# A change to a kernel

A Trainium2 kernel in raw Bass. Each change is traced through the code before it is run; then its result is given, and at the end why.

## The inputs

The reference program's inputs, by name, type and shape:

~~~text
L0_attn_a_x: float32 [16, 256, 128]
L0_attn_a_Wq: float32 [128, 128]
L0_attn_a_bq: float32 [128]
L0_attn_a_Wk: float32 [128, 128]
L0_attn_a_bk: float32 [128]
L0_attn_a_Wv: float32 [128, 128]
L0_attn_a_bv: float32 [128]
L0_attn_a_Wo: float32 [128, 128]
L0_attn_a_bo: float32 [128]
L0_attn_a_rw: float32 [16, 8, 64]
L0_attn_b_Wq: float32 [128, 128]
L0_attn_b_bq: float32 [128]
L0_attn_b_Wk: float32 [128, 128]
L0_attn_b_bk: float32 [128]
L0_attn_b_Wv: float32 [128, 128]
L0_attn_b_bv: float32 [128]
L0_attn_b_Wo: float32 [128, 128]
L0_attn_b_bo: float32 [128]
L0_ffn_wqkv: float32 [2, 128, 1536]
L0_ffn_q_scale: float32 [2, 64]
L0_ffn_k_scale: float32 [2, 64]
L0_ffn_wo: float32 [2, 512, 128]
L0_ffn_ln_g: float32 [2, 128]
L0_ffn_ln_b: float32 [2, 128]
L0_ffn_w1: float32 [2, 128, 682]
L0_ffn_b1: float32 [2, 682]
L0_ffn_w2: float32 [2, 341, 128]
L0_ffn_b2: float32 [2, 128]
~~~

## The kernel

This version passes the check below. Parts that the changes do not touch are left out, as marked.

~~~python
from contextlib import ExitStack, contextmanager
import numpy as np
import concourse.bass as bass
from concourse import mybir
F32 = mybir.dt.float32
F32R = mybir.dt.float32r
BF16 = mybir.dt.bfloat16
ACT = mybir.ActivationFunctionType
ALU = mybir.AluOpType
AX = mybir.AxisListType
P = 128
SEQS, SEQ, DIM = 16, 256, 128
TOK = SEQS * SEQ
PAIR = 2 * SEQ
PAIRS = TOK // PAIR
DEPTH = 2
HEADS, DH, WINDOW = 8, 64, 64
INNER = HEADS * DH
CHUNKS = INNER // P
HID = int(DIM * 4 * 2 / 3)
HID_CHUNKS = [(0, P), (P, P), (2 * P, HID - 2 * P)]
EPS_LN = 1e-5
MASKED = -1e30
SS_SCALE = 2.0 ** 40
SS_BIAS = 2.0 ** -64
NORM_MIN = 1e-24
def rotary_tables():
    half = np.arange(0, DH, 2, dtype=np.float64)
    freq = 1.0 / 10000.0 ** (half / DH)
    t = np.arange(SEQ, dtype=np.float64)
    ang = t[:, None] * freq[None]
    base = (half + 0.4 * DH) / (1.4 * DH)
    scale = base[None] ** ((t - SEQ // 2) / (WINDOW // 2))[:, None]
    two = lambda a: np.concatenate([a, a], 1)
    cos, sin, scale = two(np.cos(ang)), two(np.sin(ang)), two(scale)
    sign = np.where(np.arange(DH) < DH // 2, -1.0, 1.0)[None]
    qk_scale = 8.0
    tabs = np.stack([cos * scale * qk_scale, sign * sin * scale * qk_scale, cos / scale, sign * sin / scale], 1)
    return np.ascontiguousarray(tabs.reshape(2, P, 4, DH).transpose(1, 0, 2, 3)).astype(np.float32)
def window_masks():
    i = np.arange(P)[:, None]
    j = np.arange(P)[None]
    m0 = i - j
    m1 = WINDOW + i % WINDOW - j
    return np.concatenate([np.where((d >= 0) & (d <= WINDOW), 0.0, MASKED) for d in (m0, m1)], 1)
def constants():
    return {
        "c_rot": rotary_tables(),
        "c_mask": window_masks().astype(np.float32),
        "c_ident": np.eye(P, dtype=np.float32),
        "c_cent": (np.eye(P) - 1.0 / DIM).astype(np.float32),
        "c_hm": (np.arange(P)[:, None] // A_F == np.arange(16)[None] // A_DK).astype(np.float32),
        "c_mean": np.full((P, P), 1.0 / DIM, np.float32),
        "c_sel": np.stack([np.arange(P)[:, None] // 16 + 8 * h == np.arange(P)[None] // 8 for h in range(2)], 1).astype(np.float32),
        "c_dm": (np.arange(P)[:, None] % 16 == np.arange(16)[None]).astype(np.float32),
    }
def load_block(nc, K):
    with nc.Block() as block:
        @block.sync
        def _(sp):
# ... lines 61 to 69 stand in the diff
            pool.memset(K.ssb[:], SS_BIAS)
            pool.memset(K.mhalf[:], -0.5)
# ... lines 72 to 78 stand in the diff
                    pe.wait_ge(K.s.xt_out, j - 1)
                for q in range(4):
                    mm = pe.transpose(K.proj[j % 2][:, q * P:(q + 1) * P], K.tok[:, 4 * j + q, :], K.ident[:])
# ... lines 82 to 89 stand in the diff
                dve.tensor_copy(K.X[:, j * PAIR:(j + 1) * PAIR], K.proj[j % 2][:]).then_inc(K.s.xt_out, 1)
def store_block(nc, K):
    with nc.Block() as block:
        @block.vector
        def _(dve):
            for j in range(PAIRS):
                sl = slice(j * PAIR, (j + 1) * PAIR)
                dve.tensor_tensor(K.X[:, sl], K.X[:, sl], K.Y[:, sl], ALU.add).then_inc(K.s.fin_sum, 1)
            for j in range(PAIRS):
                dve.wait_ge(K.s.fin_t, j + 1)
                dve.tensor_copy(K.tok[:, 4 * j:4 * j + 4, :], K.proj[j % 2][:].rearrange("p (q c) -> p q c", c=P)).then_inc(K.s.fin_out, 1)
        @block.tensor
        def _(pe):
            for j in range(PAIRS):
                pe.wait_ge(K.s.fin_sum, j + 1)
                if j >= 2:
                    pe.wait_ge(K.s.fin_out, j - 1)
                for q in range(4):
                    t0 = j * PAIR + q * P
                    mm = pe.transpose(K.proj[j % 2][:, q * P:(q + 1) * P], K.X[:, t0:t0 + P], K.ident[:])
                mm.then_inc(K.s.fin_t, 1)
        @block.sync
        def _(sp):
            out = K.out.rearrange("b (u p) c -> p (b u) c", p=P)
            for j in range(PAIRS):
                sp.wait_ge(K.s.fin_out, j + 1)
                sp.dma_start(out[:, 4 * j:4 * j + 4, :], K.tok[:, 4 * j:4 * j + 4, :]).then_inc(K.s.stored, 16)
            sp.wait_ge(K.s.stored, 16 * PAIRS)
def norm_block(nc, K, n, add_y=False, split=False, layer=None):
    S = K.s
    cent = (K.pt[0], K.pt[1], K.sc[0], K.sc[1])
    var = (K.ss, K.ob)
    pair = lambda p: slice(p * PAIR, (p + 1) * PAIR)
    with nc.Block() as block:
        if layer is not None:
            @block.sync
            def _(sp):
                load_attention_weights(sp, K, layer)
        @block.gpsimd
        def _(pool):
            if add_y:
                for p in range(PAIRS):
                    pool.tensor_tensor(K.X[:, pair(p)], K.X[:, pair(p)], K.Y[:, pair(p)], ALU.add).then_inc(S.ln_add, 1)
            if layer is not None:
                pool.memset(K.hs, 0.0)
                split_attention_weights(pool, K, layer)
        @block.tensor
        def _(pe):
            def centre(p):
                if add_y:
                    pe.wait_ge(S.ln_add, p + 1)
                if p >= 4:
                    pe.wait_ge(S.ln_nrm, PAIRS * n + p - 3)
                pe.matmul(cent[p % 4][:], K.cent_w[:], K.X[:, pair(p)], start=True, stop=True).then_inc(S.ln_cent, 1)
            def variance(p):
                pe.wait_ge(S.ln_sq, PAIRS * n + p + 1)
                if p >= 2:
                    pe.wait_ge(S.ln_log, PAIRS * n + p - 1)
                pe.matmul(var[p % 2][:], K.mean_w[:], K.lnq[:, p % 2], start=True, stop=True).then_inc(S.ln_var, 1)
            centre(0)
            centre(1)
            for p in range(PAIRS):
                if p + 2 < PAIRS:
                    centre(p + 2)
                variance(p)
        @block.scalar
        def _(act):
            act.preload_act_table_set("natural_log_exp_and_others")
            def square(p):
                act.wait_ge(S.ln_cent, PAIRS * n + p + 1)
                if p >= 2:
                    act.wait_ge(S.ln_var, PAIRS * n + p - 1)
                act.activation(K.lnq[:, p % 2], cent[p % 4][:], ACT.Square).then_inc(S.ln_sq, 1)
            def inverse_root(p):
                act.wait_ge(S.ln_var, PAIRS * n + p + 1)
                act.activation(K.lnl[:, p % 2], var[p % 2][:], ACT.Ln, bias=K.eps[:]).then_inc(S.ln_log, 1)
                act.wait_ge(S.ln_log, PAIRS * n + p + 1)
                if p >= 2:
                    act.wait_ge(S.ln_nrm, PAIRS * n + p - 1)
                act.activation(K.lnr[:, p % 2], K.lnl[:, p % 2], ACT.Exp, scale=-0.5).then_inc(S.ln_rstd, 1)
# ... lines 170 to 200 left out
def split_attention_weights(pool, K, n):
# ... lines 202 to 206 left out
    pool.tensor_tensor(K.tab[:], K.rot, K.cols[:].unsqueeze(1).broadcast_to([P, 2, 4, DH]), ALU.mult)
# ... lines 208 to 231 left out
tokens = lambda t: slice(t * P, (t + 1) * P)
# ... lines 233 to 265 left out
def times_cos(dve, K, n, j, w, banks):
# ... lines 267 to 270 left out
    return dve.tensor_tensor(heads(K.m1[:, r, w]), heads(banks[w][:]),
                             K.tab[:, t % 2, 2 * w].unsqueeze(1).broadcast_to([P, HEADS, DH]), ALU.mult)
def times_sin(dve, K, n, j, w, banks):
# ... lines 274 to 277 left out
    return dve.tensor_tensor(halves(K.m2[:, r, w]), halves(banks[w][:])[:, :, ::-1],
                             K.tab[:, t % 2, 2 * w + 1].rearrange("p (a d) -> p a d", a=2).unsqueeze(1).broadcast_to(
# ... lines 280 to 296 left out
    S = K.s
    dve.wait_ge((S.f_h0, S.f_h1)[q % 2], 16 * PAIRS * n + 32 * (q // 2 + 1))
    if q >= 2:
        dve.wait_ge(S.f_v, TILES * n + 4 * (q - 1))
    dve.tensor_copy(K.hhi[:, q % 2], K.hs[:, q % 2]).then_inc(S.f_hi, 1)
def squares(act, K, n, j, banks):
    S = K.s
    for w in range(2):
        act.wait_ge(S.f_q, 2 * TILES * n + 2 * j + w + 1)
        if w == 0 and j >= 1:
            act.wait_ge(S.f_ss, TILES * n + j)
        act.activation(K.sq[:, w], banks[w][:], ACT.Square).then_inc(S.f_sq, 1)
def keep_values(act, K, n, m, bank):
    S = K.s
    q, t = divmod(m, 4)
    act.wait_ge(S.f_v, TILES * n + m + 1)
    if q >= 2 and t == 0:
        act.wait_ge(S.f_pv, TILES * n + 4 * (q - 1))
    act.copy(K.v[:, q % 2, slot(t)], bank[:]).then_inc(S.f_ve, 1)
def keep_queries(act, K, n, j, bank):
    S = K.s
    q, t = divmod(j, 4)
    act.wait_ge(S.f_ttq, TILES * n + j + 1)
    if q >= 2 and t == 0:
        act.wait_ge(S.f_sc, 2 * TILES * n + 8 * (q - 1))
    act.copy(K.qT[:, q % 2, :, tokens(t)], blocks(bank[:])).then_inc(S.f_tq, 1)
def sums(pool, K, n, j):
    S, r = K.s, j % 2
    for w in range(2):
        pool.wait_ge(S.f_m, 2 * TILES * n + 2 * j + w + 1)
        if j >= 2:
            pool.wait_ge((S.f_ttq, S.f_ttk)[w], TILES * n + j - 1)
        pool.tensor_tensor(K.sm[:, r, w], K.m1[:, r, w], K.m2[:, r, w], ALU.add).then_inc(S.f_sum, 1)
def scale(pool, K, n, j):
    S, r = K.s, j % 2
    for w in (1, 0):
        pool.wait_ge(S.f_sum, 2 * TILES * n + 2 * j + w + 1)
        pool.wait_ge(S.f_rn, TILES * n + j + 1)
        pool.tensor_tensor(heads(K.sm[:, r, w]), heads(K.sm[:, r, w]),
                           K.rnt[:, r, w * HEADS:(w + 1) * HEADS].unsqueeze(2).broadcast_to([P, HEADS, DH]),
                           ALU.mult).then_inc(S.f_scl, 1)
def low_parts(pool, K, n, q):
    S = K.s
    pool.wait_ge(S.f_hi, PAIRS * n + q + 1)
    pool.tensor_tensor(K.hlo[:, q % 2], K.hs[:, q % 2], K.hhi[:, q % 2].bitcast(F32), ALU.subtract).then_inc(S.f_lo, 1)
def attention_block(nc, K, n):
    S = K.s
    pt = K.pt
    begin = 0 if n % DEPTH else FIRST
    with nc.Block() as block:
        @block.sync
        def _(sp):
            def middle_values(q):
                b = q % 2
                for s in range(2):
                    sp.wait_ge(S.f_ve, TILES * n + 4 * q + 2 * s + 2)
                    sp.dma_start(K.v[0:64, b, 3 * s + 1], K.v[64:128, b, 3 * s]).then_inc((S.f_vm0, S.f_vm1)[b], 16)
                    sp.dma_start(K.v[64:128, b, 3 * s + 1], K.v[0:64, b, 3 * s + 2]).then_inc((S.f_vm0, S.f_vm1)[b], 16)
            if begin < 0:
                load_shifted(sp, K, n, 0)
                load_shifted(sp, K, n, 1)
            load_mlp_weights(sp, K, n)
            for q in range(PAIRS):
                if q + 2 < PAIRS:
                    load_shifted(sp, K, n, q + 2)
                middle_values(q)
        @block.tensor
        def _(pe):
            def values(m, i):
                if i >= 2:
                    pe.wait_ge(S.f_ot, TILES * n + i - 1)
                elif m >= 1:
                    pe.wait_ge(S.f_ve, TILES * n + m)
                split_product(pe, K, K.ob[:], m // 4, m % 4, 2).then_inc(S.f_v, 1)
            def scores(i):
                p, c = divmod(i, 4)
                b = p % 2
                if c == 0:
                    pe.wait_ge(S.f_tq, TILES * n + 4 * (p + 1))
                    pe.wait_ge(S.f_tk, TILES * n + 4 * (p + 1))
# ... lines 377 to 384 stand in the diff
                        keys = slice(first, s * SEQ + (w + 1) * WINDOW)
                        rows = slice(s * SEQ + w * WINDOW, s * SEQ + (w + 1) * WINDOW)
                        at = s * SEQ + w // 2 * P
                        for e in range(2):
                            r = slice(e * DH, (e + 1) * DH)
                            mm = pe.matmul(K.sc[e][w % 2 * 64:w % 2 * 64 + 64, at:at + keys.stop - keys.start],
                                           K.qT[r, b, c, rows], K.kT[r, b, c, keys], start=False, stop=(s == 1 and w >= 2))
                            if s == 1 and w == 2:
                                mm.then_inc(S.f_sc, 1)
            def turn_probabilities(i):
                for e in range(2):
                    pe.wait_ge(S.f_pn, 2 * TILES * n + 2 * i + e + 1)
                    pe.wait_ge((S.f_tq, S.f_tk)[e], TILES * n + min(i + LEAD, TILES))
                    for k in range(4):
                        mm = pe.transpose(pt[e][:, tokens(k)], K.prob[:, i % 2, e, k], K.ident[:])
                    mm.then_inc(S.f_pt, 1)
            def attend(i):
                p, c = divmod(i, 4)
                b, r = p % 2, i % 2
                if c == 0:
                    pe.wait_ge((S.f_vm0, S.f_vm1)[b], 32 * PAIRS * n + 64 * (p // 2 + 1))
                pe.wait_ge(S.f_p0, TILES * n + i + 1)
                pe.wait_ge(S.f_p1, TILES * n + i + 1)
                pe.wait_ge(S.f_ve, TILES * n + min(i + 5, TILES))
                if i + 5 > TILES:
                    pe.wait_ge(S.f_ot, TILES * n + i)
                for s in range(2):
                    for k, (q0, q1) in enumerate(((0, P), (P, P + 64), (P + 64, SEQ))):
                        for e in range(2):
                            hc = slice((2 * c + e) * DH, (2 * c + e + 1) * DH)
                            blk = 2 * s + min(k, 1)
                            q = slice(0, P) if k == 0 else slice((k - 1) * 64, k * 64)
                            mm = pe.matmul(K.ob[e * DH:(e + 1) * DH, s * SEQ + q0:s * SEQ + q1],
                                           K.v[:, b, 3 * s + k, hc], K.ptb[:, r, e, blk, q], start=True, stop=True)
                mm.then_inc(S.f_pv, 1)
            def turn_tile(i, j, w):
                if i >= 1:
                    pe.wait_ge((S.f_p0, S.f_p1)[w], TILES * n + i)
                elif j >= 1:
                    pe.wait_ge((S.f_tq, S.f_tk)[w], TILES * n + j)
                transposes(pe, K, n, j, w, pt[w])
            def project(i):
                p, c = divmod(i, 4)
                pe.wait_ge(S.f_ot, TILES * n + i + 1)
                if c == 0 and p >= 1:
                    pe.wait_ge(S.f_y, PAIRS * n + p)
                pe.matmul(K.ss[:], K.wo[:, c], K.ot[:, c], start=(c == 0), stop=(c == CHUNKS - 1)).then_inc(S.f_wo, 1)
            for i in range(begin, LAST):
                if 0 <= i + LEAD < TILES:
                    query_key(pe, K, n, i + LEAD, K.proj)
                if 0 <= i < TILES:
                    scores(i)
                if 0 <= i + 3 < TILES:
                    values(i + 3, i)
                if 1 <= i <= TILES:
                    turn_probabilities(i - 1)
                if 2 <= i:
                    project(i - 2)
                if 0 <= i + LEAD - 1 < TILES:
                    turn_tile(i, i + LEAD - 1, 1)
                if 1 <= i <= TILES:
                    attend(i - 1)
                if 0 <= i + LEAD - 1 < TILES:
                    turn_tile(i, i + LEAD - 1, 0)
        @block.vector
        def _(dve):
            def maxima(i):
                for e in range(2):
                    dve.wait_ge(S.f_sc, 2 * TILES * n + 2 * i + e + 1)
                    dve.tensor_reduce(K.nmax[:, e], blocks(K.sc[e][:]), AX.X, ALU.max, negate=True).then_inc(S.f_mx, 1)
            def keep_probabilities(i):
                dve.wait_ge(S.f_pt, 2 * TILES * n + 2 * i + 1)
                if i >= 2:
                    dve.wait_ge(S.f_pv, TILES * n + i - 1)
                dve.tensor_copy(K.ptb[:, i % 2, 0], blocks(pt[0][:])).then_inc(S.f_p0, 1)
            def inverses(i):
                dve.wait_ge(S.f_ex, 2 * TILES * n + 2 * i + 2)
                dve.reciprocal(K.rden[:, i % 2], K.den[:, i % 2]).then_inc(S.f_rd, 1)
            def residual(p):
                sl = slice(p * PAIR, (p + 1) * PAIR)
# ... lines 465 to 490 left out
        def _(act):
            act.preload_act_table_set("natural_log_exp_and_others")
            def exponentials(i):
                r = i % 2
                for e in range(2):
# ... lines 496 to 498 left out
                    for k in range(4):
                        ins = act.activation(K.prob[:, r, e, k], K.sc[e][:, tokens(k)], ACT.Exp,
# ... lines 501 to 536 left out
        def _(pool):
            def normalise(i):
                r = i % 2
                for e in range(2):
                    pool.wait_ge(S.f_rd, TILES * n + i + 1)
                    pool.tensor_tensor(K.prob[:, r, e], K.prob[:, r, e], K.rden[:, r, e].unsqueeze(2).broadcast_to([P, 4, P]),
# ... lines 543 to 558 left out
def mlp_block(nc, K, n):
# ... lines 560 to 562 left out
    cent = (K.pt[0], K.pt[1], K.sc[0], K.sc[1])
    var = (K.ss, K.ob)
    pair = lambda p: slice(p * PAIR, (p + 1) * PAIR)
    with nc.Block() as block:
# ... lines 567 to 579 left out
        def _(pool):
            pool.memset(K.shifted[64:128].rearrange("p (s t) -> p s t", t=SEQ)[:, :, 0:1], 0.0).then_inc(S.g_z, 1)
            if (n + 1) % DEPTH:
# ... lines 583 to 585 left out
                for j in range(LEAD):
# ... lines 587 to 590 left out
                    pool.tensor_tensor(K.rnt[:, j % 2], K.ssc[:], K.mhalf[:].broadcast_to([P, 2 * HEADS]), ALU.pow).then_inc(S.f_rn, 1)
# ... lines 592 to 594 left out
        def _(pe):
# ... lines 596 to 609 left out
            def up(x):
# ... lines 611 to 615 left out
                for side in (1, 0):
                    bank = (K.proj if side else K.sc)[x % 2]
# ... lines 618 to 710 left out
        def _(dve):
# ... lines 712 to 724 left out
            def gate(x):
# ... lines 726 to 731 left out
                dve.scalar_tensor_tensor(K.u[0:hn, x % 2], K.sc[x % 2][0:hn, :], K.colb[0:hn, 2 * m:2 * m + 1],
# ... lines 733 to 770 left out
def linear_attention_block(nc, K, A):
    S = K.s
    d = K.d
    maps = (K.proj[0], K.proj[1], K.sc[0], K.sc[1])
# ... lines 775 to 799 left out
    with nc.Block() as block:
        @block.tensor
        def _(pe):
# ... lines 803 to 806 left out
            def query_key(g, w):
                sl = slice(g * PAIR, (g + 1) * PAIR)
# ... lines 809 to 813 left out
            def values(g):
                pe.wait_ge(S.a_qk, 2 * g + 2)
                for t in range(4):
                    ts = slice(g * PAIR + t * P, g * PAIR + (t + 1) * P)
                    mm = split_product(proj[:, t * P:(t + 1) * P], (K.HI[:, ts], K.LO[:, ts]), (A.w_hi[:, 2], A.w_lo[:, 2]))
                mm.then_inc(S.a_q, 1)
            def feature_maps(g, x):
# ... lines 821 to 824 left out
                def key(kk, u):
                    r = slice(32 * (2 * jp + kk), 32 * (2 * jp + kk + 1))
# ... lines 827 to 832 left out
                for kk in range(2):
                    r = slice(32 * (2 - 2 * jp + kk), 32 * (2 - 2 * jp + kk + 1))
# ... lines 835 to 948 left out
        def _(pool):
            for g in range(PAIRS):
                for x in range(4):
                    a, jp = divmod(x, 2)
                    for kk in range(2):
# ... lines 954 to 956 left out
                        pool.tensor_tensor(part, part, A.eps[:].unsqueeze(2).broadcast_to([P, 2, 256]), ALU.add).then_inc(S.a_ke, 1)
        @block.vector
        def _(dve):
            def keep_values(g):
# ... lines 961 to 963 left out
                dve.tensor_tensor(A.v[:, g % 2, :, :, 0:16], proj[:].rearrange("p (t m d) -> p t m d", t=4, d=16),
                                  A.bv[:].rearrange("p (m d) -> p m d", d=16).unsqueeze(1).broadcast_to([P, 4, A_M, 16]),
# ... lines 966 to 977 left out
            def select(g):
# ... lines 979 to 981 left out
                for r in range(2):
                    ins = dve.tensor_tensor(A.k2[:, :, r, :, 16 * r:16 * r + 16],
                                            kvt[:].rearrange("p (s r c d) -> p s r c d", s=2, r=2, d=16)[:, :, r],
                                            A.hm[:].unsqueeze(1).unsqueeze(1).broadcast_to([P, 2, A_M, 16]), ALU.mult)
# ... lines 986 to 991 left out
            def residual(g):
                sl = slice(g * PAIR, (g + 1) * PAIR)
# ... lines 994 to 1027 left out
def column_attention_block(nc, K, B):
    S = K.s
    d = K.d
    score_banks = (K.proj[0], K.proj[1], K.sc[0], K.sc[1])
# ... lines 1032 to 1061 left out
    bank = lambda g, j: score_banks[j] if g == 0 else K.ob
    with nc.Block() as block:
        @block.sync
        def _(sp):
# ... lines 1066 to 1073 left out
            def load(q):
# ... lines 1075 to 1078 left out
                for r in range(B_ROWS):
                    for tile, at, parts in ((B.ks, 0, (2, 4)), (B.qs, 0, (0, 2)), (B.ks, 2, (2, 4)), (B.qs, 2, (1, 2)), (B.qs, 3, (0, 1))):
                        rows = slice(r * B_STEP + at * B_DH, r * B_STEP + (at + parts[1] - parts[0]) * B_DH)
# ... lines 1082 to 1119 left out
        def _(pe):
            def product(g, j):
                sl = slice(g * PAIR, (g + 1) * PAIR)
# ... lines 1123 to 1127 left out
            def scores(q, G, h):
# ... lines 1129 to 1133 left out
                for n, c in enumerate(B_HALVES[h]):
                    r, at = c // B_PER, c % B_PER * 4 + G
                    rows = slice(r * B_STEP, r * B_STEP + 4 * B_DH)
# ... lines 1137 to 1193 left out
        def _(dve):
# ... lines 1195 to 1218 left out
            def widen(q):
# ... lines 1220 to 1222 left out
                for ah in range(2):
                    src = K.pt[0][:, ah * P:(ah + 1) * P].rearrange("p (c k) -> p c k", k=32)[:, :, 0:4]
                    ins = dve.tensor_tensor(B.z[:, ah].rearrange("p (c k t) -> p c k t", c=4, k=4),
                                            src.unsqueeze(3).broadcast_to([P, 4, 4, B_T]),
                                            B.dm[:].unsqueeze(1).unsqueeze(1).broadcast_to([P, 4, 4, B_T]), ALU.mult)
# ... lines 1228 to 1234 left out
            def residual(q):
                sl = slice(q * SEQ, (q + 1) * SEQ)
# ... lines 1237 to 1276 left out
class Semaphores:
    def __init__(self, new):
        self.const_in = new("const_in")
# ... lines 1280 to 1394 left out
def ffn(nc, K, rep):
    with ExitStack() as ctx:
        def sb(name, shape, dt=F32):
            return ctx.enter_context(nc.sbuf_tensor(f"ffn{rep}_" + name, shape, dt))
        K.wqkv_hi = sb("wqkv_hi", [P, 3, INNER], F32R)
        K.wqkv_lo = sb("wqkv_lo", [P, 3, INNER], F32R)
        K.w1_hi = sb("w1_hi", [P, 6 * P], F32R)[:, 0:2 * HID]
        K.w1_lo = sb("w1_lo", [P, 6 * P], F32R)[:, 0:2 * HID]
        K.wo = sb("wo", [P, CHUNKS, P])
        K.w2 = sb("w2", [P, 3, P])
        K.colb = sb("colb", [P, 6])
        K.cols = sb("cols", [P, 4, DH])
        K.tab = sb("tab", [P, 2, 4, DH])
        K.hhi = sb("hhi", [P, 2, PAIR], F32R)
        K.hlo = sb("hlo", [P, 2, PAIR], F32R)
        K.v = sb("v", [P, 2, 6, INNER])
        K.ss16 = sb("ss16", [P, 2 * HEADS])
        K.ssc = sb("ssc", [P, 2 * HEADS])
        K.lss = sb("lss", [P, 2 * HEADS])
        K.rnt = sb("rnt", [P, 2, 2 * HEADS])
        K.nmax = sb("nmax", [P, 2, 4])
        K.den = sb("den", [P, 2, 2, 4])
        K.rden = sb("rden", [P, 2, 2, 4])
        K.prob = sb("prob", [P, 2, 2, 4, P])
        K.ptb = sb("ptb", [P, 2, 2, 4, P])
        K.ot = sb("ot", [P, CHUNKS, PAIR])
        K.m1, K.m2, K.sm = K.pa, K.pb, K.rsum
        K.sq, K.hs = K.rn[:, 0], K.rn[:, 1]
        K.qT = sb("qT", [P, 2, CHUNKS, PAIR])
        K.kT = sb("kT", [P, 2, CHUNKS, PAIR])
        K.normed, K.shifted = (x[:].rearrange("p b c t -> p (b c t)") for x in (K.qT, K.kT))
        K.stage = K.v[:].rearrange("p a b c -> p (a b c)")
        K.rot = K.stage[:, 3 * INNER:4 * INNER].rearrange("p (a b d) -> p a b d", a=2, b=4)
        K.stage1 = sb("stage1", [P, 2 * HID])
        K.ghi = sb("ghi", [P, 2, PAIR], F32R)
        K.glo = sb("glo", [P, 2, PAIR], F32R)
        K.gl, K.u = (x[:, 0].rearrange("p e k j -> p e (k j)") for x in (K.prob, K.ptb))
        n = rep * DEPTH
        norm_block(nc, K, 2 * rep + 1, layer=n)
        for l in range(DEPTH):
            attention_block(nc, K, n + l)
            mlp_block(nc, K, n + l)
def linear_attention(nc, K):
    with ExitStack() as ctx:
        def sb(name, shape, dt=F32):
            return ctx.enter_context(nc.sbuf_tensor("linear_" + name, shape, dt))
        A = Bag()
        A.w = sb("w", [P, 4, P])
        A.b = sb("b", [P, 3])
        A.eps = sb("eps", [P, 1])
        A.bv = sb("bv", [P, P])
        A.hm = sb("hm", [P, 16])
        A.bd = sb("bd", [P, 4 * A_F])
        A.w_hi = sb("w_hi", [P, 3, P], F32R)
        A.w_lo = sb("w_lo", [P, 3, P], F32R)
        A.q = sb("q", [P, 2, PAIR])
        A.k = sb("k", [P, 2, PAIR])
        A.v = sb("v", [P, 2, 4, A_M, 32])
        A.kp = sb("kp", [P, 4, A_HEADS * A_F])
        A.qp = sb("qp", [P, 2, A_M, PAIR])
        A.kvs = sb("kvs", [P, PAIR])
        A.k2 = sb("k2", [P, 2, 2, A_M, 32])
        A.lnd = sb("lnd", [P, PAIR])
        A.rd = sb("rd", [P, PAIR])
        A.on = sb("on", [P, PAIR])
        linear_attention_block(nc, K, A)
def column_attention(nc, K):
    with ExitStack() as ctx:
        def sb(name, shape, dt=F32):
            return ctx.enter_context(nc.sbuf_tensor("column_" + name, shape, dt))
        B = Bag()
        B.w = sb("w", [P, 4, P])
        B.b = sb("b", [P, 4])
        B.bs = sb("bs", [P, 2])
        B.w_hi = sb("w_hi", [P, 3, P], F32R)
        B.w_lo = sb("w_lo", [P, 3, P], F32R)
        B.full = sb("full", [P, 2, PAIR])
        B.hi = sb("hi", [P, 2, PAIR], F32R)
        B.lo = sb("lo", [P, 2, PAIR], F32R)
        B.qs = sb("qs", [P, 2, B_G, B_RUN], F32R)
        B.ks = sb("ks", [P, 2, B_G, B_RUN], F32R)
        B.kh = sb("kh", [P, 2, B_RUN // B_T, SEQ], F32R)
        B.E = sb("E", [P, 8, 2, SEQ])
        B.nm = sb("nm", [P, 8, 2])
        B.dn = sb("dn", [P, 8, 2])
        B.rd = sb("rd", [P, 4, 4, 2, 4])
        B.r = sb("r", [P, SEQ])
        B.z = sb("z", [P, 2, SEQ])
        B.sel = sb("sel", [P, 2, P])
        B.dm = sb("dm", [P, B_T])
        B.o = sb("o", [P, SEQ])
        B.scr = nc.dram_tensor("qk_parts", [SEQS, B_ROWS, 4, B_DH, B_G, B_RUN], F32, kind="Internal").ap()
        column_attention_block(nc, K, B)
@contextmanager
def split_parts(nc, K, stage):
    with nc.sbuf_tensor(stage + "_HI", [P, TOK], F32R) as K.HI, nc.sbuf_tensor(stage + "_LO", [P, TOK], F32R) as K.LO:
        yield
def build(nc, d, out):
    with ExitStack() as ctx:
        K = Bag()
        K.d, K.out = d, out
        K.s = Semaphores(lambda name: ctx.enter_context(nc.semaphore(name)))
        def sb(name, shape, dt=F32):
            return ctx.enter_context(nc.sbuf_tensor(name, shape, dt))
        def ps(name):
            return ctx.enter_context(nc.psum_tensor(name, [P, 512], F32))
        K.X = sb("X", [P, TOK])
        K.Y = sb("Y", [P, TOK])
# ... lines 1503 to 1509 stand in the diff
        K.ssb = sb("ssb", [P, 1])
        K.mhalf = sb("mhalf", [P, 1])
        K.rsb = sb("rsb", [P, 1])
        K.colp = sb("colp", [P, 3])
        K.rn = sb("rn", [P, 2, 2, PAIR])
        K.pa = sb("pa", [P, 2, 2, PAIR])
        K.pb = sb("pb", [P, 2, 2, PAIR])
        K.rsum = sb("rsum", [P, 2, 2, PAIR])
        K.lnq, K.lnl, K.lnr, K.lnf = K.pb[:, 0], K.pb[:, 1], K.rsum[:, 0], K.rsum[:, 1]
        K.proj = [ps("proj0"), ps("proj1")]
        K.sc = [ps("sc0"), ps("sc1")]
        K.pt = [ps("pt0"), ps("pt1")]
        K.ss, K.ob = ps("ss"), ps("ob")
        load_block(nc, K)
        with split_parts(nc, K, "linear"):
            K.split_n = 0
            norm_block(nc, K, 0, split=True)
            linear_attention(nc, K)
        ffn(nc, K, 0)
        with split_parts(nc, K, "column"):
            K.split_n = 1
            norm_block(nc, K, 2, add_y=True, split=True)
            column_attention(nc, K)
        ffn(nc, K, 1)
        store_block(nc, K)
OUT_SHAPE = (SEQS, SEQ, DIM)
def kernel(**inputs):
    import concourse.bacc as bacc
    from concourse.bass_utils import run_bass_kernel_spmd
    nc = bacc.Bacc("TRN2", target_bir_lowering=False, num_devices=1)
    arrays = {k: np.ascontiguousarray(v) for k, v in inputs.items()} | constants()
    d = {k: nc.dram_tensor(k, a.shape, mybir.dt.from_np(a.dtype), kind="ExternalInput").ap() for k, a in arrays.items()}
    out = nc.dram_tensor("out", OUT_SHAPE, F32, kind="ExternalOutput").ap()
    build(nc, d, out)
    r = run_bass_kernel_spmd(nc, [arrays], core_ids=[0])
    return r.results[0]["out"]
~~~

## The check

Each version is built for the chip and then run in the instruction-level simulator with its race detector on. The run must end, and the outputs must be finite and agree with the reference within bounds. A version can fail by a data race, a semaphore race, a deadlock, NaN or inf, wrong values, a read of memory that it has not written, or a refusal by the build. The simulator fills memory that was never written with NaN and refuses most reads of bytes that still belong to an earlier tile. The race detector takes semaphore waits and drains, with what follows from them, as order. Queue order serves between TensorE's matmuls and transposes, except in the row-tile case below; on another engine it does not order a compute instruction's write after an earlier compute instruction's read, whatever the distance. It also counts as data races, when nothing orders them, two engines on one PSUM bank and 32-partition quadrant, reads included; two matmuls from different row tiles of one tiling mode into one bank and quadrant; and two Pool instructions in which different Q7 cores both read or both write the same 16 partitions, the cores being counted from each operand's start partition. A wait on an engine's compute instruction covers its earlier compute instructions. Most reads of SBUF or PSUM bytes last written under another tensor's name are refused, padding included.

## Change 1, to the kernel above

~~~diff
--- before.py
+++ after.py
@@ -61,9 +61,11 @@
             sp.dma_start(K.ident[:], K.d["c_ident"]).then_inc(K.s.const_in, 16)
             sp.dma_start(K.tok[:], K.d["L0_attn_a_x"].rearrange("b (u p) c -> p (b u) c", p=P)).then_inc(K.s.x_in, 16)
             sp.dma_start(K.rsum[:, 0, 0, 0:2 * P], K.d["c_mask"]).then_inc(K.s.const_in, 16)
+            for r in range(2):
+                sp.dma_start(K.rsum[64 * r:64 * r + 64, 0, 0, 2 * P:4 * P], K.d["c_mask"][64 - 64 * r:128 - 64 * r]).then_inc(K.s.const_in, 16)
             sp.dma_start(K.mean_w[:], K.d["c_mean"]).then_inc(K.s.const_in, 16)
             sp.dma_start(K.cent_w[:], K.d["c_cent"]).then_inc(K.s.const_in, 16)
-            sp.wait_ge(K.s.const_in, 16 * 4)
+            sp.wait_ge(K.s.const_in, 16 * 6)
         @block.gpsimd
         def _(pool):
             pool.memset(K.eps[:], EPS_LN)
@@ -72,7 +74,7 @@
             pool.memset(K.rsb[:], float(20.0 * np.log(2.0)))
         @block.tensor
         def _(pe):
-            pe.wait_ge(K.s.const_in, 16 * 4)
+            pe.wait_ge(K.s.const_in, 16 * 6)
             pe.wait_ge(K.s.x_in, 16)
             for j in range(PAIRS):
                 if j >= 2:
@@ -82,8 +84,8 @@
                 mm.then_inc(K.s.xt_done, 1)
         @block.vector
         def _(dve):
-            dve.wait_ge(K.s.const_in, 16 * 4)
-            dve.tensor_copy(K.mask[:], K.rsum[:, 0, 0, 0:2 * P])
+            dve.wait_ge(K.s.const_in, 16 * 6)
+            dve.tensor_copy(K.mask[:], K.rsum[:, 0, 0].rearrange("p (x k) -> p x k", x=2))
             dve.tensor_copy(K.identb[:], K.ident[:])
             for j in range(PAIRS):
                 dve.wait_ge(K.s.xt_done, j + 1)
@@ -377,8 +379,10 @@
                 for e in range(2):
                     if i >= 1:
                         pe.wait_ge(S.f_ex, 2 * TILES * n + 2 * (i - 1) + e + 1)
-                    pe.matmul(K.sc[e][:].rearrange("p (s k) -> p s k", s=2), K.identb[:],
-                              K.mask[:].unsqueeze(1).broadcast_to([P, 2, 2 * P]), start=True, stop=False)
+                    for g in range(2):
+                        r = slice(64 * e, 64 * e + 64)
+                        pe.matmul(K.sc[e][64 * g:64 * g + 64].rearrange("p (s k) -> p s k", s=2), K.identb[r, r],
+                                  K.mask[r, g ^ e].unsqueeze(1).broadcast_to([64, 2, 2 * P]), start=True, stop=False)
                 for s in range(2):
                     for w in (1, 0, 3, 2):
                         first = s * SEQ + max(0, w - 1) * WINDOW
@@ -1503,7 +1507,7 @@
         K.tok = K.Y[:].rearrange("p (j c) -> p j c", c=P)
         K.ident = sb("ident", [P, P])
         K.identb = sb("identb", [P, P], BF16)
-        K.mask = sb("mask", [P, 2 * P], BF16)
+        K.mask = sb("mask", [P, 2, 2 * P], BF16)
         K.mean_w = sb("mean_w", [P, P])
         K.cent_w = sb("cent_w", [P, P])
         K.eps = sb("eps", [P, 1])
~~~

### Trace

1. The hunks, in order.
- Load, sync queue: two more DMAs of `c_mask` into `K.rsum[.., 0, 0, 2P:4P]`. `const_in` now gets six increments of 16, and the queue's final wait becomes 96.
- Load, tensor queue: wait 64 to 96.
- Load, vector queue: wait 64 to 96. The mask copy now has shape [128, 2, 256].
- `scores`: one 128x128 mask matmul per head bank `K.sc[e]` becomes two of 64 rows by 64 columns, reading `K.identb[r, r]` and `K.mask[r, g ^ e]`.
- Allocation: `K.mask` grows from [P, 256] to [P, 2, 256] BF16.

2. DMA count and shapes. The increments on `const_in` are for ident, the first mask, two shifted masks, mean and cent. That is 6 x 16 = 96, matching all three waits. The token load uses `x_in`. The old constant 4 agrees with ident, mask, mean and cent. The waits ask for the full sum of every DMA on the semaphore, so completion out of order cannot satisfy one early; the Trainium skill's DMA page says an intermediate value does not tell which bytes have landed, but 96 is the final value.
For r=0 the destination is partitions 0-63, columns 256-511, and the source rows are `[64:128]`. For r=1 it is partitions 64-127 from rows `[0:64]`. Each side is [64, 256]. `rsum` has PAIR = 512 in its last dimension, so column 511 is the last legal one. The first mask DMA writes columns 0-255, so the three destinations are disjoint.

3. Does the vector copy read something unwritten? `K.rsum[:, 0, 0].rearrange("p (x k) -> p x k", x=2)` covers columns 0-511 on 128 partitions. Columns 0-255 come from the first DMA, and 256-511 from the two halves. All bytes are written under the name `rsum`, and the copy follows `dve.wait_ge(K.s.const_in, 16 * 6)`. Output and input are both [128, 2, 256], and the FP32 to BF16 cast is on VectorE in SBUF. Later, `K.lnr` aliases `rsum[:, 0]`; its first writer is in `norm_block`, a separate Block after load. The copy has no increment of its own, exactly like the neighbouring `identb` copy, but later copies on the same engine increment `xt_out`, and the consumers are several blocks on. Closed.

4. Are the mask values in the right place? `c_mask` rows belong to output partitions. x=0 holds row p at partition p. x=1 holds row p+64 at p < 64 and row p-64 at p >= 64.
- e=0, g=0: r = 0..63, x=0, rows 0-63 into output partitions 0-63.
- e=0, g=1: r = 0..63, x=1, rows 64-127 into output partitions 64-127.
- e=1, g=0: r = 64..127, x=1, rows 0-63 into 0-63.
- e=1, g=1: r = 64..127, x=0, rows 64-127 into 64-127.
`identb[r, r]` is a diagonal 64x64 block of the identity, so the product is the mask rows unchanged. All four give rows 64g..64g+63 at partitions 64g..64g+63, as the full identity product did.

5. Operand legality. Stationary is [64, 64] BF16 and moving is [64, 2, 256] BF16 with a zero step in the middle; both start at partition 64e. Output is [64, 2, 256] FP32, 512 columns in one bank, starting at partition 64g. The tile position follows from the start partitions 0 or 64, and the contraction lengths agree at 64. The following score matmuls already take `K.qT[r, ...]` at rows 64e and write partitions 64*(w%2), so the same four positions are in use. The local `r` is reassigned in the score loop before use there; `g` collides with nothing printed in `scores`.

6. Do two row tiles meet in one bank? The danger is a matmul from rows 0-63 and one from rows 64-127 into the same bank and quadrant. The mask for `sc[0]` uses rows 0-63 for both g; the scores into `sc[0]` use r = 0..63. Everything for `sc[1]` uses rows 64-127. The swapped x=1 copy is what keeps the row tile tied to e when g differs. Had g picked the rows, the mask for e=0, g=1 would have come from row tile 64 while the scores came from row tile 0. As written, each bank sees a single row tile, and queue order serves between its mask and its scores.

7. Accumulation bits. `start=True` at g=0 clears the bank on quadrants 0 and 1; g=1 clears quadrants 2 and 3, since the Trainium skill's PSUM page gives the zero region as the bank times the quadrants written. Is a mask already laid in the other half lost? No: the two regions are disjoint, and both are written before the first score of that bank. Each mask covers all 512 columns, so every `start=False` score finds its bit set and adds. For w in (1, 0, 3, 2) the outputs alternate halves; the stop at s=1 falls on w=3 for the upper half and w=2 for the lower, so each of the new groups gets its stop.

8. Reuse of the banks over the loop. At i=0 there is no wait, and earlier users of `sc` sit in earlier Blocks. At i=1 the queue waits `f_ex` for 2*TILES*n + e + 1 before either g matmul of bank e; at a middle i=5 for base + 8 + e + 1; at the last tile the same form holds. Both g matmuls stand after that wait. The exponentials' own wait lines are left out, but this wait still covers the same bytes it did when one matmul wrote them all.
Could `f_sc` increments now come in the wrong order, since two row tiles run side by side? Within one i the e=0 and e=1 final scores were already on separate row tiles. Across i, the e=1 mask waits for exponentials of both heads of i-1 before any score of i is issued, so the old increments are in. Readers that wait for an odd count at e=0 rest on the unchanged score lines: the bank-0 score carrying the increment stands before the bank-1 one on the queue, and matmuls complete in program order by the TensorE page. Closed.

9. Other users and space. Whether an omitted line reads `K.mask` in its old shape is not visible; the only printed reader is `scores`. Likewise any omitted use of `const_in` cannot be checked. Space grows by 512 bytes per partition. The feed-forward stage sums to about 68,400 bytes outer plus 126,600 inner, near 195,000 against roughly 212,992. The column stage has sizes in constants not printed, so its total cannot be formed.

10. Weighing. No fault was found. The riskiest new access is the cross pair, `g ^ e` = 1, writing half 1-e of `sc[e]`; it closes on `K.mask[r, g ^ e]` with `r = slice(64 * e, 64 * e + 64)`, which keeps the row tile equal to that of the scores and the rows correct. The forecast is a pass, with a small remainder for omitted lines.

Verdict before the run: it passes the check (chance of passing: 90 in 100).

### Result

The version passed the check. It also gave the right result on a Trainium2 chip.

## Why change 1 passed

A near version failed with a data race:

~~~text
PsumBankConflict: PSUM bank conflict (core 0): PE WRITE(sc0) and the earlier PE WRITE(sc0) both use PSUM bank 2, partitions 64-95, and nothing orders them: the earlier instruction is PE instruction #1031 and engine PE is only synchronized with PE instructions through #1023. PSUM collision: two Tensor Engine matmuls from different row tiles (stationary operands at SBUF partitions 64 and 0, tiling mode 64x64) write the same PSUM bank quadrant (partitions 64-127 and 64-127) without ordering. The PE array runs different row tiles of one tiling mode concurrently; on trn2 this is NRT error 1004 (PSUM_COLLISION) at 4 or more fp32 columns per matmul and silently wrong sums at 1-2 columns.
[cut]
~~~

From that version to this one:

~~~diff
--- before.py
+++ after.py
@@ -381,7 +381,7 @@
                         pe.wait_ge(S.f_ex, 2 * TILES * n + 2 * (i - 1) + e + 1)
                     for g in range(2):
-                        r = slice(64 * (g ^ e), 64 * (g ^ e) + 64)
+                        r = slice(64 * e, 64 * e + 64)
                         pe.matmul(K.sc[e][64 * g:64 * g + 64].rearrange("p (s k) -> p s k", s=2), K.identb[r, r],
-                                  K.mask[r, e].unsqueeze(1).broadcast_to([64, 2, 2 * P]), start=True, stop=False)
+                                  K.mask[r, g ^ e].unsqueeze(1).broadcast_to([64, 2, 2 * P]), start=True, stop=False)
                 for s in range(2):
                     for w in (1, 0, 3, 2):
~~~

The change could most easily have broken on the row tiles that meet in one score bank. The scores write `K.sc[e]` from `K.qT[r, b, c, rows]` with `r = slice(e * DH, (e + 1) * DH)`, so bank `sc[e]` takes its operands from rows 64e on. The line `r = slice(64 * e, 64 * e + 64)` gives both mask matmuls of that bank the same rows, whichever half `g` they write. `K.mask[r, g ^ e]` then picks the copy holding the right mask rows, so the values stay right too.

The near version took `64 * (g ^ e)`. For e=0, g=1 the mask came from partitions 64-127 into `sc0` partitions 64-127, while the w=1 and w=3 scores came from partitions 0-63 into the same place. The message reports this: "stationary operands at SBUF partitions 64 and 0", both writing "64-127" of `sc0`. It names no source lines; the pair is likely that mask and a w=1 score. By the formula, e=1 has the same mix in `sc1` (not run as a separate case).

The deciding rule stands in the message and in the Trainium skill's PSUM page: different row tiles of one tiling mode may not write one bank and quadrant unordered. Queue order serves within one row tile, by the stated check.

The trace in hindsight. The forecast was right. Step 6 decided it: it asked whether two row tiles meet in one bank and described the near version's fault ("Had g picked the rows") before that run was given. Step 4's four placements, step 7's stops on w=3 and w=2, step 8's count for i=5 and step 9's sums of about 68,400 and 126,600 bytes all recount correctly. Step 8 rested partly on the left-out wait lines of `exponentials`, and step 9 left open unseen uses of `K.mask` and `const_in` and the column stage's space. The pass settles those doubts for this version in the simulator; the separate chip run shows the right result there.

To carry over. When a full-array matmul into a PSUM bank is cut into row tiles, check that every matmul of the same tiling mode into that bank and quadrant takes its operands from the same row tile, or is ordered by a wait or an explicit drain. Then check that the data was laid out on those rows.
